# Seeding the semaphores behind first-trip waits and moving their thresholds across the four-layer graph kernel

A Trainium2 kernel in raw Bass, reviewed for correctness before it was run.

## The reference

~~~python
import numpy as np
import jax
import jax.numpy as jnp
def _softmax(x, axis=-1):
    return jax.nn.softmax(x, axis=axis)
def _gelu(x):
    return jax.nn.gelu(x, approximate=True)
def _silu(x):
    return jax.nn.silu(x)
def _sigmoid(x):
    return jax.nn.sigmoid(x)
def _layernorm(x, axis=-1, eps=1e-05):
    m = jnp.mean(x, axis=axis, keepdims=True)
    v = jnp.var(x, axis=axis, keepdims=True)
    return (x - m) / jnp.sqrt(v + eps)
def _scatter_add(tgt, idx, src, axis=0):
    return tgt.at[idx].add(src)
def _segment_sum(src, seg, n):
    return jax.ops.segment_sum(src, seg, n)
kernel_name = 'mk_adj_resnorm_d4_adj_r2_c964ce'
def setup_inputs(seed: int=0):
    np.random.seed(seed)
    _w = jnp.asarray
    def _rec_inputs():
        import jax
        import jax.numpy as jnp
        _gk = jax.random.key(seed)
        x = -0.0005207 + 1.001 * jax.random.normal(jax.random.fold_in(_gk, 1), (8192, 128), jnp.float32)
        _a = jax.random.bernoulli(jax.random.fold_in(_gk, 2), 0.000488281, (8192, 8192))
        _a = jnp.logical_or(_a, jnp.swapaxes(_a, -1, -2))
        _a = jnp.logical_or(_a, jnp.eye(8192, dtype=bool))
        adj = _a.astype(jnp.int32)
        return (x, adj)
    x, adj = _rec_inputs()
    def _L0_gnn_setup():
        import jax, jax.numpy as jnp
        import numpy as np
        NEG_INF = -9000000000000000.0
        key = jax.random.key(seed)
        k1, k2, k3, k4 = jax.random.split(key, 4)
        N, F = (4096, 128)
        node = jax.random.normal(k1, (N, F), dtype=jnp.float32)
        adj = jax.random.randint(k2, (N, N), 0, 2, dtype=jnp.int32)
        W = jax.random.normal(k3, (F, F), dtype=jnp.float32) * (1.0 / np.sqrt(F))
        a = jax.random.normal(k4, (2 * F, 1), dtype=jnp.float32) * (1.0 / np.sqrt(F))
        return {'node': node, 'adj': adj, 'W': W, 'a': a}
    _L0_gnn_all = _L0_gnn_setup()
    _L0_gnn_in = {k: v for k, v in _L0_gnn_all.items() if k in ('W', 'a')}
    del _L0_gnn_all
    def _L1_gnn_setup():
        import jax, jax.numpy as jnp
        import numpy as np
        N = 2048
        IN_F = 128
        OUT_F = 128
        HEADS = 4
        HEAD_DIM = OUT_F // HEADS
        ALPHA = 0.2
        NEG_INF = -9000000000000000.0
        LN_EPS = 1e-05
        key = jax.random.key(seed)
        k1, k2, k3, k4 = jax.random.split(key, 4)
        x = jax.random.normal(k1, (N, IN_F), dtype=jnp.float32)
        adj = jax.random.randint(k2, (N, N), 0, 2, dtype=jnp.int32)
        def xavier(k, shape, gain=1.414):
            fan_in, fan_out = (shape[0], shape[1])
            bound = gain * np.sqrt(6.0 / (fan_in + fan_out))
            return jax.random.uniform(k, shape, jnp.float32, -bound, bound)
        W = xavier(k3, (IN_F, OUT_F))
        a = xavier(k4, (2 * HEAD_DIM, 1))
        gamma = jnp.ones((OUT_F,), jnp.float32)
        beta = jnp.zeros((OUT_F,), jnp.float32)
        return {'x': x, 'adj': adj, 'W': W, 'a': a, 'gamma': gamma, 'beta': beta}
    _L1_gnn_all = _L1_gnn_setup()
    _L1_gnn_in = {k: v for k, v in _L1_gnn_all.items() if k in ('W', 'a', 'gamma', 'beta')}
    del _L1_gnn_all
    def _L2_gnn_setup():
        import jax, jax.numpy as jnp
        import numpy as np
        N = 8192
        D = 128
        key = jax.random.key(seed)
        k1, k2, k3, k4 = jax.random.split(key, 4)
        x = jax.random.normal(k1, (N, D), dtype=jnp.float32)
        adj = jax.random.randint(k2, (N, N), 0, 2, dtype=jnp.int32)
        W = jax.random.normal(k3, (D, D), dtype=jnp.float32) * 0.05
        b = jax.random.normal(k4, (D,), dtype=jnp.float32) * 0.05
        return {'x': x, 'adj': adj, 'W': W, 'b': b}
    _L2_gnn_all = _L2_gnn_setup()
    _L2_gnn_in = {k: v for k, v in _L2_gnn_all.items() if k in ('W', 'b')}
    del _L2_gnn_all
    def _L3_gnn_setup():
        import jax, jax.numpy as jnp
        import numpy as np
        N, F_IN, F_OUT = (4096, 128, 128)
        ALPHA = 0.2
        NEG = -9000000000000000.0
        key = jax.random.key(seed)
        k1, k2, k3, k4, k5 = jax.random.split(key, 5)
        h = jax.random.normal(k1, (N, F_IN), dtype=jnp.float32)
        adj = jax.random.randint(k2, (N, N), 0, 2, dtype=jnp.int32)
        W_w = jax.random.normal(k3, (F_IN, F_OUT), dtype=jnp.float32) / np.sqrt(F_IN)
        W_b = jax.random.normal(k4, (F_OUT,), dtype=jnp.float32) * 0.01
        a = jax.random.normal(k5, (2 * F_OUT, 1), dtype=jnp.float32) / np.sqrt(2 * F_OUT)
        return {'h': h, 'adj': adj, 'W_w': W_w, 'W_b': W_b, 'a': a}
    _L3_gnn_all = _L3_gnn_setup()
    _L3_gnn_in = {k: v for k, v in _L3_gnn_all.items() if k in ('W_w', 'W_b', 'a')}
    del _L3_gnn_all
    return {'x': x, 'adj': adj, 'L0_gnn_W': _L0_gnn_in['W'], 'L0_gnn_a': _L0_gnn_in['a'], 'L1_gnn_W': _L1_gnn_in['W'], 'L1_gnn_a': _L1_gnn_in['a'], 'L1_gnn_gamma': _L1_gnn_in['gamma'], 'L1_gnn_beta': _L1_gnn_in['beta'], 'L2_gnn_W': _L2_gnn_in['W'], 'L2_gnn_b': _L2_gnn_in['b'], 'L3_gnn_W_w': _L3_gnn_in['W_w'], 'L3_gnn_W_b': _L3_gnn_in['W_b'], 'L3_gnn_a': _L3_gnn_in['a']}
def reference(x, adj, L0_gnn_W, L0_gnn_a, L1_gnn_W, L1_gnn_a, L1_gnn_gamma, L1_gnn_beta, L2_gnn_W, L2_gnn_b, L3_gnn_W_w, L3_gnn_W_b, L3_gnn_a):
    import jax
    import jax.numpy as jnp
    def _L0_gnn_ref(node, adj, W, a):
        import jax, jax.numpy as jnp
        import numpy as np
        NEG_INF = -9000000000000000.0
        h = node @ W
        Fdim = W.shape[0]
        s1 = h @ a[:Fdim, 0]
        s2 = h @ a[Fdim:, 0]
        e = jax.nn.leaky_relu(s1[:, None] + s2[None, :], negative_slope=0.01)
        e = jnp.where(adj > 0, e, jnp.float32(NEG_INF))
        att = jax.nn.softmax(e, axis=1)
        return h + att @ node
    def _L1_gnn_ref(x, adj, W, a, gamma, beta):
        import jax, jax.numpy as jnp
        import numpy as np
        N = 2048
        IN_F = 128
        OUT_F = 128
        HEADS = 4
        HEAD_DIM = OUT_F // HEADS
        ALPHA = 0.2
        NEG_INF = -9000000000000000.0
        LN_EPS = 1e-05
        n = x.shape[0]
        h = (x @ W).reshape(n, HEADS, HEAD_DIM)
        a1 = a[:HEAD_DIM, 0]
        a2 = a[HEAD_DIM:, 0]
        s = jnp.einsum('nhd,d->nh', h, a1) + jnp.einsum('nhd,d->nh', h, a2)
        s = jnp.where(s >= 0, s, ALPHA * s)
        e = jnp.broadcast_to(s[:, :, None], (n, HEADS, n))
        mask = adj[:, None, :] > 0
        e = jnp.where(mask, e, NEG_INF)
        attn = jax.nn.softmax(e, axis=-1)
        h_prime = jnp.einsum('ihj,jhd->ihd', attn, h).reshape(n, OUT_F)
        mu = jnp.mean(h_prime, axis=-1, keepdims=True)
        var = jnp.var(h_prime, axis=-1, keepdims=True)
        out = (h_prime - mu) * jax.lax.rsqrt(var + LN_EPS) * gamma + beta
        return out
    def _L2_gnn_ref(x, adj, W, b):
        import jax, jax.numpy as jnp
        import numpy as np
        N = 8192
        D = 128
        a = (adj == 1).astype(x.dtype)
        deg = jnp.sum(a, axis=1, keepdims=True)
        agg = jnp.einsum('ij,jf->if', a, x) / deg
        return agg @ W.T + b
    def _L3_gnn_ref(h, adj, W_w, W_b, a):
        import jax, jax.numpy as jnp
        import numpy as np
        N, F_IN, F_OUT = (4096, 128, 128)
        ALPHA = 0.2
        NEG = -9000000000000000.0
        Wh = h @ W_w + W_b
        a1 = a[:F_OUT, 0]
        a2 = a[F_OUT:, 0]
        e = jax.nn.leaky_relu((Wh @ a1)[:, None] + (Wh @ a2)[None, :], negative_slope=ALPHA)
        attention = jnp.where(adj > 0, e, NEG)
        attention = jax.nn.softmax(attention, axis=1)
        h_prime = attention @ Wh
        return h_prime
    x = _layernorm(x + _L0_gnn_ref(x, adj, L0_gnn_W, L0_gnn_a), axis=-1)
    x = _layernorm(x + _L1_gnn_ref(x, adj, L1_gnn_W, L1_gnn_a, L1_gnn_gamma, L1_gnn_beta), axis=-1)
    x = _layernorm(x + _L2_gnn_ref(x, adj, L2_gnn_W, L2_gnn_b), axis=-1)
    x = _layernorm(x + _L3_gnn_ref(x, adj, L3_gnn_W_w, L3_gnn_W_b, L3_gnn_a), axis=-1)
    return x
_drawn_inputs = setup_inputs
def setup_inputs(seed=0):
    import zlib
    import numpy as np
    out = dict(_drawn_inputs(seed))
    spreads = {'L1_gnn_gamma': (1.0, 0.2), 'L1_gnn_beta': (0.0, 0.1)}
    factors = {'L3_gnn_W_b': 8.0}
    for name, (base, spread) in spreads.items():
        noise = np.random.default_rng([zlib.crc32(name.encode()), seed]).standard_normal(out[name].shape)
        drawn = base * np.exp(spread * noise) if base else spread * noise
        out[name] = jnp.asarray(drawn.astype(out[name].dtype))
    for name, factor in factors.items():
        out[name] = (out[name] * factor).astype(out[name].dtype)
    return out
~~~

## The kernel before

This version passed the check below.

~~~python
import concourse.bass as bass
from concourse import mybir
from contextlib import ExitStack
F32 = mybir.dt.float32
F16 = mybir.dt.float16
F8 = mybir.dt.float8e5
I32 = mybir.dt.int32
U8 = mybir.dt.uint8
ALU = mybir.AluOpType
ACT = mybir.ActivationFunctionType
AX = mybir.AxisListType
RMAX = bass.bass_isa.ReduceOp.max
P = 128
BW = 2048
BANK = 512
SLOTS = 4
CAP = 80.0
EPS = 1e-5
CODE_OF_1 = 60.0
SPLIT = 4096.0
def graph_layers(nc, x, x_t, adj, w0, w0_t, a0, w1, gamma, beta, w2_t, b2, w3, w3_t, a3, b3, out):
    N, D = x.shape
    NT = N // P
    NB = N // BW
    BT = BW // P
    NQ = NT // SLOTS
    BK = BW // BANK
    with ExitStack() as ctx:
        def sb(name, shape, dt):
            return ctx.enter_context(nc.sbuf_tensor(name, shape, dt))
        def sem(name):
            return ctx.enter_context(nc.semaphore(name))
        code_dram = nc.dram_tensor("code_dram", [NB * NT, P, BW], U8, kind="Internal").ap()
        x_in = sb("x_in", [P, NT, D], F32)
        x_cur = sb("x_cur", [P, NT, D], F32)
        shared = sb("shared", [P, NT * D], F32)
        w_row = shared[:, :]
        parts = shared[:, :].bitcast(F16).rearrange("p (h t d) -> p h t d", h=2, t=NT)
        adj_sb = sb("adj_sb", [P, SLOTS, BW], I32)
        prob = sb("prob", [P, SLOTS, BW], F32)
        mask = prob[:, :, :].rearrange("p s w -> p (s w)").bitcast(F16)[:, 0:SLOTS * BW].rearrange(
            "p (s w) -> p s w", s=SLOTS)
        code = sb("code", [P, SLOTS, BW], U8)
        code_f8 = code[:, :, :].bitcast(F8)
        sums_t = sb("sums_t", [P, BW], F32)
        res = sb("res", [P, BT, D], F32)
        sq = sb("sq", [P, BW], F32)
        sq3 = sq[:, :].rearrange("p (t d) -> p t d", d=D)
        x_t_sb = [sums_t[:, :], sq[:, :]]
        xs = sb("xs", [P, SLOTS, D], F32)
        ident = sb("ident", [P, P], F32)
        ones = sb("ones", [P, P], F32)
        inv_n = sb("inv_n", [P, 1], F32)
        eps_c = sb("eps_c", [P, 1], F32)
        fold_t = sb("fold_t", [P, P], F32)
        proj = [sb(f"proj{n}", [P, D], F32) for n in range(4)]
        w_raw = sb("w_raw", [P, 4, D], F32)
        w_tr = [prob[:, n, 0:D] for n in range(2)]
        gamma_b = sb("gamma_b", [P, D], F32)
        beta_b = sb("beta_b", [P, D], F32)
        a_cols = sb("a_cols", [P, 4], F32)
        b3_col = sb("b3_col", [P, 1], F32)
        b_rows = sb("b_rows", [1, 2, D], F32)
        b3_wide = prob[:, 2, 0:D]
        sv0 = sb("sv0", [P, 3], F32)
        sv3 = sb("sv3", [P, 2], F32)
        c3 = sb("c3", [P, 2], F32)
        s_nat = sb("s_nat", [P, NT, 3], F32)
        x_part = sb("x_part", [P, NB, D], F32)
        mean_row = sb("mean_row", [1, D], F32)
        t_col = sb("t_col", [P, 1], F32)
        s_max = sb("s_max", [P, 2], F32)
        w_log = sb("w_log", [P, NT], F32)
        s2_rel = sb("s2_rel", [P, NT], F32)
        w_nat = sb("w_nat", [P, NT], F32)
        r_nat = sb("r_nat", [P, NT], F32)
        v_nat = sb("v_nat", [P, NT], F32)
        v_mean = sb("v_mean", [P, NT], F32)
        den = sb("den", [P, 3, BT], F32)
        stat = sb("stat", [P, 4, BT], F32)
        acc = ctx.enter_context(nc.psum_tensor("acc", [P, BK, BANK], F32))
        epi = [ctx.enter_context(nc.psum_tensor(f"epi{n}", [P, BANK], F32)) for n in range(2)]
        tr_ps = ctx.enter_context(nc.psum_tensor("tr_ps", [P, BANK], F32))
        small = ctx.enter_context(nc.psum_tensor("small", [P, BANK], F32))
        DEN = small[:, 0:BT]
        SNAT = small[:, 16:16 + 3 * BT].rearrange("p (t c) -> p t c", c=3)
        ROW = small[0:1, 128:256]
        COL = small[:, 256:257]
        weights_in = sem("weights_in")
        x_loaded = sem("x_loaded")
        x_t_in = [sem(f"x_t_in{n}") for n in range(2)]
        consts_ready = sem("consts_ready")
        fold_ready = sem("fold_ready")
        fold_products = sem("fold_products")
        weights_ready = sem("weights_ready")
        h_ready = sem("h_ready")
        h_used = sem("h_used")
        s0_ready = sem("s0_ready")
        s0_used = sem("s0_used")
        dve_chain = sem("dve_chain")
        adj_in = [sem(f"adj_in{k}") for k in range(SLOTS)]
        adj_coded = sem("adj_coded")
        code_stored = [sem(f"code_stored{k}") for k in range(SLOTS)]
        out_stored = sem("out_stored")
        named = {}
        def of(layer, name):
            key = f"l{layer}_{name}"
            if key not in named:
                named[key] = sem(key)
            return named[key]
        LAYERS = (0, 1, 2, 3)
        ATTENTION = {0: 0.01, 3: 0.2}
        MEAN_ROWS = (0, 1, 3)
        LAYER_NORMS = {0: 1, 1: 2, 2: 1, 3: 1}
        S_NEXT = {2: 2}
        block = ctx.enter_context(nc.Block())
        @block.sync
        def _(sp):
            for dst, src in ((w_raw[:, 0, :], w0), (w_tr[0], w0_t), (w_raw[:, 1, :], w1), (w_raw[:, 2, :], w2_t),
                             (w_raw[:, 3, :], w3), (w_tr[1], w3_t), (a_cols[:, 0:2], a0), (a_cols[:, 2:4], a3),
                             (b3_col[:, :], b3.rearrange("(d a) -> d a", a=1)),
                             (b_rows[0:1, 0, :], b2.rearrange("(a d) -> a d", a=1)),
                             (b_rows[0:1, 1, :], b3.rearrange("(a d) -> a d", a=1)),
                             (gamma_b[:, :], gamma.partition_broadcast(P)),
                             (beta_b[:, :], beta.partition_broadcast(P))):
                sp.dma_start(dst, src).then_inc(weights_in, 16)
            for n in range(2):
                sp.dma_start(x_t_sb[n], x_t[:, n * BW:(n + 1) * BW]).then_inc(x_t_in[n], 16)
            sp.dma_start(x_in[:, :, :], x.rearrange("(t p) d -> p t d", p=P)).then_inc(x_loaded, 16)
            for n in range(2):
                sp.wait_ge(s0_ready, n + 1)
                sp.dma_start(x_t_sb[n], x_t[:, (n + 2) * BW:(n + 3) * BW]).then_inc(x_t_in[n], 16)
            for k in range(SLOTS):
                sp.dma_start(adj_sb[:, k, :], adj[k]).then_inc(adj_in[k], 16)
            with sp.Fori(1, NB * NQ) as q:
                for k in range(SLOTS):
                    sp.wait_ge(of(0, "prob_ready"), (q - 1) * SLOTS + (k + 1))
                    sp.wait_ge(adj_coded, (q - 1) * SLOTS + (k + 1))
                    sp.dma_start(adj_sb[:, k, :], adj[q * SLOTS + k]).then_inc(adj_in[k], 16)
            for k in range(SLOTS):
                sp.wait_ge(code_stored[k], 16 * NB * NQ)
            for layer in (1, 2, 3):
                for k in range(SLOTS):
                    if layer > 1:
                        sp.wait_ge(of(layer - 1, "prob_ready"), NB * NT)
                    sp.dma_start(code[:, k, :], code_dram[k]).then_inc(of(layer, f"code_in{k}"), 16)
                with sp.Fori(1, NB * NQ) as q:
                    for k in range(SLOTS):
                        sp.wait_ge(of(layer, "prob_ready"), (q - 1) * SLOTS + (k + 1))
                        sp.dma_start(code[:, k, :],
                                     code_dram[q * SLOTS + k]).then_inc(of(layer, f"code_in{k}"), 16)
        @block.gpsimd
        def _(pool):
            nc.gpsimd.memset(ones[:, :], 1.0).then_inc(consts_ready, 1)
            nc.gpsimd.memset(inv_n[:, :], 1.0 / N).then_inc(consts_ready, 1)
            nc.gpsimd.memset(eps_c[:, :], EPS).then_inc(consts_ready, 1)
            nc.gpsimd.memset(ident[:, :], 0.0).then_inc(consts_ready, 1)
            pool.wait_ge(consts_ready, 4)
            nc.gpsimd.affine_select(out=ident[:, :], in_=ident[:, :], compare_op=ALU.not_equal, fill=1.0, base=0,
                                    pattern=[[-1, P]], channel_multiplier=1).then_inc(consts_ready, 1)
            for layer in ATTENTION:
                pool.wait_ge(of(layer, "smax_ready"), 1)
                nc.gpsimd.partition_all_reduce(s_max[:, 1:2], s_max[:, 0:1], P, RMAX).then_inc(of(layer, "s_all"), 1)
        @block.scalar
        def _(act):
            def exps(layer):
                al = ATTENTION[layer]
                act.wait_ge(of(layer, "logs_ready"), 1)
                if layer:
                    act.wait_ge(of(layer - 1, "x_stored"), NB)
                nc.scalar.activation(w_nat[:, :], w_log[:, :], ACT.Exp).then_inc(of(layer, "exps_ready"), 1)
                nc.scalar.activation(r_nat[:, :], s2_rel[:, :], ACT.Exp, scale=1.0 - al)\
                    .then_inc(of(layer, "exps_ready"), 1)
                nc.scalar.activation(v_nat[:, :], s2_rel[:, :], ACT.Exp, scale=al)\
                    .then_inc(of(layer, "exps_ready"), 1)
            def row_copies(layer):
                with act.Fori(0, NT // 8) as g:
                    for n in range(2):
                        act.wait_ge(of(layer, "row_ready"), g * 2 + (n + 1))
                        nc.scalar.copy(w_row[:, bass.ds((g * 2 + n) * BANK, BANK)], epi[n][:, :])\
                            .then_inc(of(layer, "row_copied"), 1)
            def stationary(layer, j, k, count):
                act.wait_ge(of(layer, "prob_used"), count)
                src = x_in if layer == 0 else x_cur
                nc.scalar.activation(xs[:, k, 1:D], src[:, j, 1:D], ACT.Identity, scale=v_nat[:, j],
                                     bias=v_mean[:, j]).then_inc(of(layer, "xs_ready"), 1)
                nc.scalar.copy(xs[:, k, 0:1], v_nat[:, j]).then_inc(of(layer, "xs_ready"), 1)
            def epilogue(layer, ib):
                act.wait_ge(of(layer, "prob_used"), ib * NT + (NT + SLOTS))
                for b in range(BK):
                    nc.scalar.copy(sums_t[:, b * BANK:(b + 1) * BANK], acc[:, b, :])\
                        .then_inc(of(layer, "sums_ready"), 1)
                for n in range(LAYER_NORMS[layer]):
                    c = ib * LAYER_NORMS[layer] + (n + 1)
                    act.wait_ge(of(layer, "centered"), c)
                    nc.scalar.activation(sq3, res[:, :, :], ACT.Square).then_inc(of(layer, "squared"), 1)
                    act.wait_ge(of(layer, "var_ready"), c)
                    nc.scalar.activation(stat[:, 2, :], stat[:, 1, :], ACT.Sqrt, scale=1.0 / D, bias=eps_c[:, 0:1])\
                        .then_inc(of(layer, "std_ready"), 1)
                act.wait_ge(of(layer, "res_ready"), ib + 1)
                if layer == 3:
                    act.dma_start(out.rearrange("(b t p) d -> b p t d", p=P, t=BT)[ib], res[:, :, :])\
                        .then_inc(out_stored, 16)
                else:
                    nc.scalar.copy(x_cur[:, bass.ds(ib * BT, BT), :], res[:, :, :]).then_inc(of(layer, "x_stored"), 1)
                if layer in S_NEXT:
                    for g in range(BK):
                        act.wait_ge(of(layer, "tr_ready"), ib * BK + (g + 1))
                        nc.scalar.copy(sq[:, g * BANK:(g + 1) * BANK], tr_ps[:, :])\
                            .then_inc(of(layer, "tr_copied"), 1)
            for layer in LAYERS:
                if layer in ATTENTION:
                    exps(layer)
                    row_copies(layer)
                    act.wait_ge(of(layer, "bias_ready"), 1)
                    with act.Fori(0, NB) as ib:
                        with act.Fori(0, NQ) as q:
                            for k in range(SLOTS):
                                step = ib * NT + q * SLOTS + k
                                if layer == 0:
                                    act.wait_ge(adj_in[k], (ib * NQ + q) * 16 + 16)
                                    act.wait_ge(code_stored[k], (ib * NQ + q) * 16)
                                stationary(layer, bass.ds(q * SLOTS + k, 1), k, step + 1)
                                if layer == 0:
                                    nc.scalar.activation(code_f8[:, k, :], adj_sb[:, k, :], ACT.Relu, saturate=False)\
                                        .then_inc(adj_coded, 1)
                                if layer == 0:
                                    act.wait_ge(adj_coded, step + 1)
                                    act.dma_start(code_dram[step], code[:, k, :])\
                                        .then_inc(code_stored[k], 16)
                        epilogue(layer, ib)
                else:
                    act.wait_ge(of(layer - 1, "x_stored"), NB)
                    with act.Fori(0, NB) as ib:
                        nc.scalar.activation(parts[:, 0, bass.ds(ib * BT, BT), 1:D], x_cur[:, bass.ds(ib * BT, BT), 1:D],
                                             ACT.Copy, scale=SPLIT).then_inc(of(layer, "hi_ready"), 1)
                    with act.Fori(0, NB) as ib:
                        epilogue(layer, ib)
            act.wait_ge(out_stored, 16 * NB)
        @block.vector
        def _(dve):
            count = [0]
            def link(ins):
                count[0] += 1
                ins.then_inc(dve_chain, 1)
                dve.wait_ge(dve_chain, count[0])
            def prepare_weights():
                dve.wait_ge(consts_ready, 5)
                nc.vector.tensor_copy(fold_t[:, :], ident[:, :]).then_inc(fold_ready, 1)
                nc.vector.tensor_copy(proj[0][:, :], ident[:, :]).then_inc(fold_ready, 1)
                dve.wait_ge(fold_ready, 2)
                nc.vector.memset(fold_t[0:1, :], -1.0).then_inc(fold_ready, 1)
                nc.vector.memset(proj[0][:, 0:1], -1.0).then_inc(fold_ready, 1)
                dve.wait_ge(fold_ready, 4)
                nc.vector.memset(fold_t[0:1, 0:1], 0.0).then_inc(fold_ready, 1)
                nc.vector.memset(proj[0][0:1, 0:1], 0.0).then_inc(fold_ready, 1)
                dve.wait_ge(weights_in, 16 * 13)
                nc.vector.tensor_scalar(b3_wide, ones[:, :], b3_col[:, 0:1], None, ALU.mult).then_inc(fold_ready, 1)
                dve.wait_ge(fold_products, 1)
                link(nc.vector.tensor_scalar(proj[1][:, :], epi[0][:, 0:D], 1.0 / SPLIT, None, ALU.mult))
                link(nc.vector.tensor_scalar(proj[2][:, :], epi[0][:, D:2 * D], 1.0 / SPLIT, None, ALU.mult))
                link(nc.vector.tensor_copy(proj[3][:, :], epi[0][:, 2 * D:3 * D]))
                link(nc.vector.tensor_copy(proj[2][0:1, :], b_rows[0:1, 0, :]))
                link(nc.vector.tensor_copy(proj[3][0:1, :], b_rows[0:1, 1, :]))
                link(nc.vector.memset(sv0[:, 2:3], 1.0 / D))
                link(nc.vector.tensor_copy(sv0[:, 0:2], epi[1][:, 0:2]))
                link(nc.vector.tensor_copy(sv3[:, :], epi[1][:, 2:4]))
                nc.vector.tensor_copy(c3[:, :], epi[1][:, 4:6]).then_inc(weights_ready, 1)
            def first_products():
                dve.wait_ge(x_loaded, 16)
                for ib in range(NB):
                    for g in range(BK):
                        t = ib * BT + g * 4
                        dve.wait_ge(h_ready, ib * BK + g + 1)
                        nc.vector.tensor_tensor(x_cur[:, t:t + 4, :],
                                                epi[g % 2][:, :].rearrange("p (t d) -> p t d", d=D),
                                                x_in[:, t:t + 4, :], ALU.add).then_inc(h_used, 1)
                    dve.wait_ge(s0_ready, ib + 1)
                    nc.vector.tensor_copy(s_nat[:, ib * BT:(ib + 1) * BT, :], SNAT).then_inc(s0_used, 1)
                    nc.vector.tensor_reduce(x_part[:, ib, :], x_in[:, ib * BT:(ib + 1) * BT, :].rearrange("p t d -> p d t"),
                                            AX.X, ALU.add).then_inc(of(0, "sum_ready"), 1)
            def mean_row_copy(layer):
                if layer:
                    dve.wait_ge(of(layer, "col_ready"), 1)
                    nc.vector.tensor_copy(t_col[:, :], COL).then_inc(of(layer, "col_copied"), 1)
                dve.wait_ge(of(layer, "mean_product"), 1)
                if layer == 3:
                    nc.vector.tensor_tensor(mean_row[:, :], ROW, b_rows[0:1, 1, :], ALU.add)\
                        .then_inc(of(layer, "mean_ready"), 1)
                else:
                    nc.vector.tensor_copy(mean_row[:, :], ROW).then_inc(of(layer, "mean_ready"), 1)
            def attention_rows(layer):
                al = ATTENTION[layer]
                if layer == 0:
                    dve.wait_ge(s0_used, NB)
                else:
                    dve.wait_ge(of(2, "s_copied"), NB)
                    for c in range(2):
                        link(nc.vector.tensor_scalar(s_nat[:, :, c], s_nat[:, :, c], c3[:, c:c + 1], None, ALU.add))
                nc.vector.tensor_reduce(s_max[:, 0:1], s_nat[:, :, 1], AX.X, ALU.max)\
                    .then_inc(of(layer, "smax_ready"), 1)
                dve.wait_ge(of(layer, "s_all"), 1)
                link(nc.vector.tensor_scalar(w_log[:, :], s_nat[:, :, 0], s_max[:, 1:2], 1.0 - al, ALU.add, ALU.mult))
                link(nc.vector.tensor_scalar(w_log[:, :], w_log[:, :], CAP, None, ALU.min))
                nc.vector.tensor_scalar(s2_rel[:, :], s_nat[:, :, 1], s_max[:, 1:2], None, ALU.subtract)\
                    .then_inc(of(layer, "logs_ready"), 1)
                dve.wait_ge(of(layer, "exps_ready"), 3)
                with dve.Fori(0, NT // 8) as g:
                    for n in range(2):
                        dve.wait_ge(of(layer, "row_copied"), g * 2 + (n + 1))
                        for k in range(4):
                            t = bass.ds(g * 8 + (n * 4 + k), 1)
                            nc.vector.tensor_scalar(prob[:, k, n * P:(n + 1) * P], ident[:, :], w_nat[:, t], None,
                                                    ALU.mult).then_inc(of(layer, "diag_ready"), 1)
                if layer == 0:
                    nc.vector.scalar_tensor_tensor(v_mean[:, :], v_nat[:, :], -1.0, s_nat[:, :, 2], ALU.mult,
                                                   ALU.mult).then_inc(of(layer, "bias_ready"), 1)
                else:
                    nc.vector.memset(v_mean[:, :], 0.0).then_inc(of(layer, "bias_ready"), 1)
                dve.wait_ge(of(layer, "row_copied"), NT // 4 + 2)
                dve.wait_ge(of(layer, "exps_ready"), 3)
            CHAIN = {0: 6, 1: 13, 2: 5, 3: 6}
            def epilogue(layer, ib):
                done = [0]
                def tie(ins):
                    done[0] += 1
                    ins.then_inc(of(layer, "chain"), 1)
                    dve.wait_ge(of(layer, "chain"), ib * CHAIN[layer] + done[0])
                mean_rows = layer in MEAN_ROWS
                dve.wait_ge(of(layer, "sums_ready"), ib * BK + BK)
                if mean_rows:
                    nc.vector.tensor_scalar(sq[0:1, :], sums_t[0:1, :], 0.0, None, ALU.is_equal)\
                        .then_inc(of(layer, "zrow_ready"), 1)
                dve.wait_ge(of(layer, "den_ready"), ib + 1)
                if mean_rows:
                    tie(nc.vector.tensor_scalar(den[:, 0, :], DEN, 0.0, None, ALU.is_equal))
                    tie(nc.vector.tensor_tensor(den[:, 1, :], den[:, 0, :], DEN, ALU.add))
                else:
                    tie(nc.vector.tensor_copy(den[:, 1, :], DEN))
                tie(nc.vector.reciprocal(den[:, 2, :], den[:, 1, :]))
                if layer == 3:
                    dve.wait_ge(out_stored, ib * 16)
                else:
                    dve.wait_ge(of(layer, "x_stored"), ib)
                for g in range(BK):
                    dve.wait_ge(of(layer, "proj_ready"), ib * BK + (g + 1))
                    for k in range(4):
                        t = g * 4 + k
                        src = epi[g % 2][:, k * D:(k + 1) * D]
                        if layer == 1:
                            ins = nc.vector.tensor_scalar(res[:, t, :], src, den[:, 2, t:t + 1], None, ALU.mult)
                        else:
                            ins = nc.vector.scalar_tensor_tensor(
                                res[:, t, :], src, den[:, 2, t:t + 1],
                                x_cur[:, bass.ds(ib * BT + t, 1), :].rearrange("p a d -> p (a d)"), ALU.mult, ALU.add)
                    ins.then_inc(of(layer, "proj_read"), 1)
                dve.wait_ge(of(layer, "proj_read"), ib * BK + (BK + 2))
                norms = LAYER_NORMS[layer]
                for n in range(norms):
                    c = ib * norms + (n + 1)
                    tie(nc.vector.tensor_reduce(stat[:, 0, :], res[:, :, :], AX.X, ALU.add))
                    tie(nc.vector.tensor_scalar(stat[:, 0, :], stat[:, 0, :], -1.0 / D, None, ALU.mult))
                    nc.vector.tensor_tensor(res[:, :, :], res[:, :, :],
                                            stat[:, 0, :].unsqueeze(2).to_broadcast([P, BT, D]), ALU.add)\
                        .then_inc(of(layer, "centered"), 1)
                    dve.wait_ge(of(layer, "squared"), c)
                    nc.vector.tensor_reduce(stat[:, 1, :], sq3, AX.X, ALU.add).then_inc(of(layer, "var_ready"), 1)
                    dve.wait_ge(of(layer, "std_ready"), c)
                    tie(nc.vector.reciprocal(stat[:, 3, :], stat[:, 2, :]))
                    ins = nc.vector.tensor_tensor(res[:, :, :], res[:, :, :],
                                                  stat[:, 3, :].unsqueeze(2).to_broadcast([P, BT, D]), ALU.mult)
                    if n == norms - 1:
                        ins.then_inc(of(layer, "res_ready"), 1)
                    else:
                        tie(ins)
                        tie(nc.vector.tensor_tensor(res[:, :, :], res[:, :, :],
                                                    gamma_b[:, :].unsqueeze(1).to_broadcast([P, BT, D]), ALU.mult))
                        tie(nc.vector.tensor_tensor(res[:, :, :], res[:, :, :],
                                                    beta_b[:, :].unsqueeze(1).to_broadcast([P, BT, D]), ALU.add))
                        tie(nc.vector.tensor_tensor(res[:, :, :], res[:, :, :], x_cur[:, bass.ds(ib * BT, BT), :],
                                                    ALU.add))
                if layer + 1 in MEAN_ROWS:
                    dve.wait_ge(of(layer, "res_ready"), ib + 1)
                    nc.vector.tensor_reduce(x_part[:, bass.ds(ib, 1), :].rearrange("p a d -> p (a d)"),
                                            res[:, :, :].rearrange("p t d -> p d t"), AX.X, ALU.add)\
                        .then_inc(of(layer + 1, "sum_ready"), 1)
                if layer in S_NEXT:
                    dve.wait_ge(of(layer, "s_ready"), ib + 1)
                    nc.vector.tensor_copy(s_nat[:, bass.ds(ib * BT, BT), 0:2], SNAT[:, :, 0:2])\
                        .then_inc(of(layer, "s_copied"), 1)
                assert done[0] == CHAIN[layer], (layer, done[0])
            prepare_weights()
            first_products()
            for layer in LAYERS:
                if layer in ATTENTION:
                    mean_row_copy(layer)
                    attention_rows(layer)
                    raw = adj_sb if layer == 0 else code
                    raw_in = adj_in if layer == 0 else [of(3, f"code_in{k}") for k in range(SLOTS)]
                    with dve.Fori(0, NB) as ib:
                        with dve.Fori(0, NQ) as q:
                            for pair in range(0, SLOTS, 2):
                                step = ib * NT + q * SLOTS + pair
                                for k in range(pair, pair + 2):
                                    j = bass.ds(q * SLOTS + k, 1)
                                    dve.wait_ge(of(layer, "prob_used"), step + (k - pair + 1))
                                    nc.vector.tensor_scalar(prob[:, k, :], w_row[:, bass.ds(ib * BW, BW)], r_nat[:, j],
                                                            1.0, ALU.mult, ALU.max).then_inc(of(layer, "t_ready"), 1)
                                for k in range(pair, pair + 2):
                                    dve.wait_ge(of(layer, "t_ready"), step + (k - pair + 1))
                                    dve.wait_ge(raw_in[k], (ib * NQ + q) * 16 + 16)
                                    nc.vector.scalar_tensor_tensor(prob[:, k, :], raw[:, k, :], 0.0, prob[:, k, :],
                                                                   ALU.is_gt, ALU.mult)\
                                        .then_inc(of(layer, "prob_ready"), 1)
                        epilogue(layer, ib)
                else:
                    link(nc.vector.memset(parts[:, 0, :, 0:1], 1.0))
                    link(nc.vector.memset(parts[:, 1, :, 0:1], 0.0))
                    with dve.Fori(0, NB) as ib:
                        bt = bass.ds(ib * BT, BT)
                        dve.wait_ge(of(layer, "hi_ready"), ib + 1)
                        nc.vector.scalar_tensor_tensor(parts[:, 1, bt, 1:D], x_cur[:, bt, 1:D], SPLIT,
                                                       parts[:, 0, bt, 1:D], ALU.mult, ALU.subtract)\
                            .then_inc(of(layer, "lo_ready"), 1)
                    if layer == 1:
                        mean_row_copy(layer)
                    with dve.Fori(0, NB) as ib:
                        with dve.Fori(0, NQ) as q:
                            for k in range(SLOTS):
                                step = ib * NT + q * SLOTS + k
                                dve.wait_ge(of(layer, f"code_in{k}"), (ib * NQ + q) * 16 + 16)
                                dve.wait_ge(of(layer, "prob_used"), step + 1)
                                nc.vector.tensor_scalar(mask[:, k, :], code[:, k, :], 0.0 if layer == 1 else CODE_OF_1, None,
                                                        ALU.is_gt if layer == 1 else ALU.is_equal)\
                                    .then_inc(of(layer, "prob_ready"), 1)
                        epilogue(layer, ib)
        @block.tensor
        def _(pe):
            def prepare_weights():
                pe.wait_ge(weights_in, 16 * 13)
                pe.wait_ge(fold_ready, 7)
                for n in range(3):
                    nc.tensor.matmul(epi[0][:, n * D:(n + 1) * D], fold_t[:, :], w_raw[:, n + 1, :], start=True, stop=True)
                nc.tensor.matmul(epi[1][:, 0:2], w_tr[0], a_cols[:, 0:2], start=True, stop=True)
                nc.tensor.matmul(epi[1][:, 2:4], w_tr[1], a_cols[:, 2:4], start=True, stop=True)
                nc.tensor.matmul(epi[1][:, 4:6], b3_wide, a_cols[:, 2:4], start=True, stop=True)\
                    .then_inc(fold_products, 1)
                pe.wait_ge(weights_ready, 1)
            def first_products():
                for ib in range(NB):
                    n = ib % 2
                    pe.wait_ge(x_t_in[n], 16 * (ib // 2 + 1))
                    for g in range(BK):
                        if ib * BK + g >= 2:
                            pe.wait_ge(h_used, ib * BK + g - 1)
                        for k in range(4):
                            t = g * 4 + k
                            mm = nc.tensor.matmul(epi[g % 2][:, k * D:(k + 1) * D], x_t_sb[n][:, t * P:(t + 1) * P],
                                                  w_raw[:, 0, :], start=True, stop=True)
                        mm.then_inc(h_ready, 1)
                    if ib:
                        pe.wait_ge(s0_used, ib)
                    for t in range(BT):
                        mm = nc.tensor.matmul(SNAT[:, t, :], x_t_sb[n][:, t * P:(t + 1) * P], sv0[:, :],
                                              start=True, stop=True)
                    mm.then_inc(s0_ready, 1)
            def mean_products(layer):
                pe.wait_ge(of(layer, "sum_ready"), NB)
                if layer == 0:
                    pe.wait_ge(s0_used, NB)
                elif layer - 1 in S_NEXT:
                    pe.wait_ge(of(layer - 1, "s_copied"), NB)
                if layer == 0:
                    for b in range(NB):
                        mm = nc.tensor.matmul(ROW, inv_n[:, :], x_part[:, b, :], start=(b == 0), stop=(b == NB - 1))
                    mm.then_inc(of(0, "mean_product"), 1)
                    return
                for b in range(NB):
                    mm = nc.tensor.matmul(COL, x_part[:, b, :], inv_n[:, :], start=(b == 0), stop=(b == NB - 1))
                mm.then_inc(of(layer, "col_ready"), 1)
                pe.wait_ge(of(layer, "col_copied"), 1)
                nc.tensor.matmul(ROW, t_col[:, :], w_raw[:, layer, :], start=True, stop=True)\
                    .then_inc(of(layer, "mean_product"), 1)
            def row_products(layer):
                pe.sem_inc(of(layer, "row_copied"), 2)
                with pe.Fori(0, NT // 8) as g:
                    for n in range(2):
                        pe.wait_ge(of(layer, "row_copied"), g * 2 + (n + 1))
                        for k in range(4):
                            pe.wait_ge(of(layer, "diag_ready"), g * 8 + (n * 4 + k + 1))
                            mm = nc.tensor.matmul(epi[n][:, k * P:(k + 1) * P], ones[:, :], prob[:, k, n * P:(n + 1) * P],
                                                  start=True, stop=True)
                        mm.then_inc(of(layer, "row_ready"), 1)
            def epilogue(layer, ib):
                mean_rows = layer in MEAN_ROWS
                pe.wait_ge(of(layer, "sums_ready"), ib * BK + BK)
                if layer in S_NEXT:
                    pe.wait_ge(of(layer, "s_copied"), ib)
                for t in range(BT):
                    mm = nc.tensor.matmul(DEN[:, t:t + 1], sums_t[:, t * P:(t + 1) * P], ident[:, 0:1],
                                          start=True, stop=True)
                mm.then_inc(of(layer, "den_ready"), 1)
                if mean_rows:
                    pe.wait_ge(of(layer, "mean_ready"), 1)
                    pe.wait_ge(of(layer, "zrow_ready"), ib + 1)
                for g in range(BK):
                    pe.wait_ge(of(layer, "proj_read"), ib * BK + (g + 1))
                    for k in range(4):
                        t = g * 4 + k
                        o = epi[g % 2][:, k * D:(k + 1) * D]
                        mm = nc.tensor.matmul(o, sums_t[:, t * P:(t + 1) * P], proj[layer][:, :], start=True,
                                              stop=not mean_rows)
                        if mean_rows:
                            mm = nc.tensor.matmul(o, sq[0:1, t * P:(t + 1) * P], mean_row[:, :], start=False, stop=True)
                    mm.then_inc(of(layer, "proj_ready"), 1)
                if layer in S_NEXT:
                    pe.wait_ge(of(layer, "res_ready"), ib + 1)
                    for g in range(BK):
                        pe.wait_ge(of(layer, "tr_copied"), ib * BK + g)
                        for k in range(4):
                            mm = nc.tensor.transpose(tr_ps[:, k * P:(k + 1) * P], res[:, g * 4 + k, :], ident[:, :])
                        mm.then_inc(of(layer, "tr_ready"), 1)
                    pe.wait_ge(of(layer, "tr_copied"), ib * BK + BK)
                    for t in range(BT):
                        mm = nc.tensor.matmul(SNAT[:, t, 0:2], sq[:, t * P:(t + 1) * P], sv3[:, :], start=True, stop=True)
                    mm.then_inc(of(layer, "s_ready"), 1)
            def quad(layer, ib, q, first, last):
                for k in range(SLOTS):
                    step = ib * NT + q * SLOTS + k
                    pe.wait_ge(of(layer, "prob_ready"), step + 1)
                    start, stop = first and k == 0, last and k == SLOTS - 1
                    if layer in ATTENTION:
                        pe.wait_ge(of(layer, "xs_ready"), step * 2 + 2)
                        for b in range(BK):
                            mm = nc.tensor.matmul(acc[:, b, :], xs[:, k, :], prob[:, k, b * BANK:(b + 1) * BANK],
                                                  start=start, stop=stop)
                    else:
                        for h in range(2):
                            w = parts[:, h, bass.ds(q * SLOTS + k, 1), :].rearrange("p a d -> p (a d)")
                            for b in range(BK):
                                mm = nc.tensor.matmul(acc[:, b, :], w, mask[:, k, b * BANK:(b + 1) * BANK],
                                                      start=start and h == 0, stop=stop and h == 1)
                    mm.then_inc(of(layer, "prob_used"), 1)
            prepare_weights()
            first_products()
            for layer in LAYERS:
                if layer in MEAN_ROWS:
                    mean_products(layer)
                if layer in ATTENTION:
                    row_products(layer)
                else:
                    pe.wait_ge(of(layer, "lo_ready"), NB)
                pe.sem_inc(of(layer, "prob_used"), SLOTS)
                pe.sem_inc(of(layer, "proj_read"), 2)
                with pe.Fori(0, NB) as ib:
                    pe.wait_ge(of(layer, "sums_ready"), ib * BK)
                    quad(layer, ib, 0, True, False)
                    with pe.Fori(1, NQ - 1) as q:
                        quad(layer, ib, q, False, False)
                    quad(layer, ib, NQ - 1, False, True)
                    epilogue(layer, ib)
_LAYOUT = {
    "x": lambda i: i["x"],
    "x_t": lambda i: i["x"].T,
    "adj": lambda i: i["adj"].T.reshape(i["adj"].shape[1] // P, P, i["adj"].shape[0] // BW, BW)
    .transpose(2, 0, 1, 3).reshape(-1, P, BW),
    "w0": lambda i: i["L0_gnn_W"], "w0_t": lambda i: i["L0_gnn_W"].T,
    "a0": lambda i: i["L0_gnn_a"].reshape(2, -1).T,
    "w1": lambda i: i["L1_gnn_W"], "gamma": lambda i: i["L1_gnn_gamma"], "beta": lambda i: i["L1_gnn_beta"],
    "w2_t": lambda i: i["L2_gnn_W"].T, "b2": lambda i: i["L2_gnn_b"],
    "w3": lambda i: i["L3_gnn_W_w"], "w3_t": lambda i: i["L3_gnn_W_w"].T,
    "a3": lambda i: i["L3_gnn_a"].reshape(2, -1).T, "b3": lambda i: i["L3_gnn_W_b"],
}
def kernel(**inputs):
    import numpy as _np
    import concourse.bacc as _bacc
    from concourse import mybir as _mybir
    from concourse.bass_utils import run_bass_kernel_spmd as _run
    nc = _bacc.Bacc("TRN2", target_bir_lowering=False, num_devices=1)
    inputs = {name: _np.asarray(a) for name, a in inputs.items()}
    arrays, args = {}, []
    for name, lay in _LAYOUT.items():
        a = _np.ascontiguousarray(lay(inputs))
        arrays[f"in_{name}"] = a
        args.append(nc.dram_tensor(f"in_{name}", a.shape, _mybir.dt.from_np(a.dtype), kind="ExternalInput").ap())
    out = nc.dram_tensor("out_0", inputs["x"].shape, _mybir.dt.float32, kind="ExternalOutput").ap()
    graph_layers(nc, *args, out)
    r = _run(nc, [arrays], core_ids=[0])
    return r.results[0]["out_0"]
~~~

## The change

The kernel runs four graph layers with hand-placed semaphores, and several of its buffer-reuse waits had a threshold of zero on the first trip of a loop. This version gives each of those semaphores a starting credit with `sem_inc`, in the manner already used for `prob_used`, `proj_read` and `row_copied`. Every wait on such a semaphore is raised by the same credit. The data path, the buffers and the arithmetic stay as they were.

~~~diff
--- before.py
+++ after.py
@@ -137,9 +137,9 @@
                     sp.wait_ge(of(0, "prob_ready"), (q - 1) * SLOTS + (k + 1))
                     sp.wait_ge(adj_coded, (q - 1) * SLOTS + (k + 1))
                     sp.dma_start(adj_sb[:, k, :], adj[q * SLOTS + k]).then_inc(adj_in[k], 16)
             for k in range(SLOTS):
-                sp.wait_ge(code_stored[k], 16 * NB * NQ)
+                sp.wait_ge(code_stored[k], 16 * NB * NQ + 16)
             for layer in (1, 2, 3):
                 for k in range(SLOTS):
                     if layer > 1:
                         sp.wait_ge(of(layer - 1, "prob_ready"), NB * NT)
@@ -166,9 +166,9 @@
             def exps(layer):
                 al = ATTENTION[layer]
                 act.wait_ge(of(layer, "logs_ready"), 1)
                 if layer:
-                    act.wait_ge(of(layer - 1, "x_stored"), NB)
+                    act.wait_ge(of(layer - 1, "x_stored"), NB + 1)
                 nc.scalar.activation(w_nat[:, :], w_log[:, :], ACT.Exp).then_inc(of(layer, "exps_ready"), 1)
                 nc.scalar.activation(r_nat[:, :], s2_rel[:, :], ACT.Exp, scale=1.0 - al)\
                     .then_inc(of(layer, "exps_ready"), 1)
                 nc.scalar.activation(v_nat[:, :], s2_rel[:, :], ACT.Exp, scale=al)\
@@ -207,8 +207,10 @@
                     for g in range(BK):
                         act.wait_ge(of(layer, "tr_ready"), ib * BK + (g + 1))
                         nc.scalar.copy(sq[:, g * BANK:(g + 1) * BANK], tr_ps[:, :])\
                             .then_inc(of(layer, "tr_copied"), 1)
+            for k in range(SLOTS):
+                act.sem_inc(code_stored[k], 16)
             for layer in LAYERS:
                 if layer in ATTENTION:
                     exps(layer)
                     row_copies(layer)
@@ -218,9 +220,9 @@
                             for k in range(SLOTS):
                                 step = ib * NT + q * SLOTS + k
                                 if layer == 0:
                                     act.wait_ge(adj_in[k], (ib * NQ + q) * 16 + 16)
-                                    act.wait_ge(code_stored[k], (ib * NQ + q) * 16)
+                                    act.wait_ge(code_stored[k], (ib * NQ + q) * 16 + 16)
                                 stationary(layer, bass.ds(q * SLOTS + k, 1), k, step + 1)
                                 if layer == 0:
                                     nc.scalar.activation(code_f8[:, k, :], adj_sb[:, k, :], ACT.Relu, saturate=False)\
                                         .then_inc(adj_coded, 1)
@@ -229,15 +231,15 @@
                                     act.dma_start(code_dram[step], code[:, k, :])\
                                         .then_inc(code_stored[k], 16)
                         epilogue(layer, ib)
                 else:
-                    act.wait_ge(of(layer - 1, "x_stored"), NB)
+                    act.wait_ge(of(layer - 1, "x_stored"), NB + 1)
                     with act.Fori(0, NB) as ib:
                         nc.scalar.activation(parts[:, 0, bass.ds(ib * BT, BT), 1:D], x_cur[:, bass.ds(ib * BT, BT), 1:D],
                                              ACT.Copy, scale=SPLIT).then_inc(of(layer, "hi_ready"), 1)
                     with act.Fori(0, NB) as ib:
                         epilogue(layer, ib)
-            act.wait_ge(out_stored, 16 * NB)
+            act.wait_ge(out_stored, 16 * NB + 16)
         @block.vector
         def _(dve):
             count = [0]
             def link(ins):
@@ -293,9 +295,9 @@
                 al = ATTENTION[layer]
                 if layer == 0:
                     dve.wait_ge(s0_used, NB)
                 else:
-                    dve.wait_ge(of(2, "s_copied"), NB)
+                    dve.wait_ge(of(2, "s_copied"), NB + 1)
                     for c in range(2):
                         link(nc.vector.tensor_scalar(s_nat[:, :, c], s_nat[:, :, c], c3[:, c:c + 1], None, ALU.add))
                 nc.vector.tensor_reduce(s_max[:, 0:1], s_nat[:, :, 1], AX.X, ALU.max)\
                     .then_inc(of(layer, "smax_ready"), 1)
@@ -326,9 +328,9 @@
                     done[0] += 1
                     ins.then_inc(of(layer, "chain"), 1)
                     dve.wait_ge(of(layer, "chain"), ib * CHAIN[layer] + done[0])
                 mean_rows = layer in MEAN_ROWS
-                dve.wait_ge(of(layer, "sums_ready"), ib * BK + BK)
+                dve.wait_ge(of(layer, "sums_ready"), ib * BK + 2 * BK)
                 if mean_rows:
                     nc.vector.tensor_scalar(sq[0:1, :], sums_t[0:1, :], 0.0, None, ALU.is_equal)\
                         .then_inc(of(layer, "zrow_ready"), 1)
                 dve.wait_ge(of(layer, "den_ready"), ib + 1)
@@ -338,11 +340,11 @@
                 else:
                     tie(nc.vector.tensor_copy(den[:, 1, :], DEN))
                 tie(nc.vector.reciprocal(den[:, 2, :], den[:, 1, :]))
                 if layer == 3:
-                    dve.wait_ge(out_stored, ib * 16)
-                else:
-                    dve.wait_ge(of(layer, "x_stored"), ib)
+                    dve.wait_ge(out_stored, ib * 16 + 16)
+                else:
+                    dve.wait_ge(of(layer, "x_stored"), ib + 1)
                 for g in range(BK):
                     dve.wait_ge(of(layer, "proj_ready"), ib * BK + (g + 1))
                     for k in range(4):
                         t = g * 4 + k
@@ -391,8 +393,12 @@
                 assert done[0] == CHAIN[layer], (layer, done[0])
             prepare_weights()
             first_products()
             for layer in LAYERS:
+                if layer == 3:
+                    dve.sem_inc(out_stored, 16)
+                else:
+                    dve.sem_inc(of(layer, "x_stored"), 1)
                 if layer in ATTENTION:
                     mean_row_copy(layer)
                     attention_rows(layer)
                     raw = adj_sb if layer == 0 else code
@@ -468,9 +474,9 @@
                 pe.wait_ge(of(layer, "sum_ready"), NB)
                 if layer == 0:
                     pe.wait_ge(s0_used, NB)
                 elif layer - 1 in S_NEXT:
-                    pe.wait_ge(of(layer - 1, "s_copied"), NB)
+                    pe.wait_ge(of(layer - 1, "s_copied"), NB + 1)
                 if layer == 0:
                     for b in range(NB):
                         mm = nc.tensor.matmul(ROW, inv_n[:, :], x_part[:, b, :], start=(b == 0), stop=(b == NB - 1))
                     mm.then_inc(of(0, "mean_product"), 1)
@@ -492,11 +498,11 @@
                                                   start=True, stop=True)
                         mm.then_inc(of(layer, "row_ready"), 1)
             def epilogue(layer, ib):
                 mean_rows = layer in MEAN_ROWS
-                pe.wait_ge(of(layer, "sums_ready"), ib * BK + BK)
+                pe.wait_ge(of(layer, "sums_ready"), ib * BK + 2 * BK)
                 if layer in S_NEXT:
-                    pe.wait_ge(of(layer, "s_copied"), ib)
+                    pe.wait_ge(of(layer, "s_copied"), ib + 1)
                 for t in range(BT):
                     mm = nc.tensor.matmul(DEN[:, t:t + 1], sums_t[:, t * P:(t + 1) * P], ident[:, 0:1],
                                           start=True, stop=True)
                 mm.then_inc(of(layer, "den_ready"), 1)
@@ -515,13 +521,13 @@
                     mm.then_inc(of(layer, "proj_ready"), 1)
                 if layer in S_NEXT:
                     pe.wait_ge(of(layer, "res_ready"), ib + 1)
                     for g in range(BK):
-                        pe.wait_ge(of(layer, "tr_copied"), ib * BK + g)
+                        pe.wait_ge(of(layer, "tr_copied"), ib * BK + (g + 1))
                         for k in range(4):
                             mm = nc.tensor.transpose(tr_ps[:, k * P:(k + 1) * P], res[:, g * 4 + k, :], ident[:, :])
                         mm.then_inc(of(layer, "tr_ready"), 1)
-                    pe.wait_ge(of(layer, "tr_copied"), ib * BK + BK)
+                    pe.wait_ge(of(layer, "tr_copied"), ib * BK + (BK + 1))
                     for t in range(BT):
                         mm = nc.tensor.matmul(SNAT[:, t, 0:2], sq[:, t * P:(t + 1) * P], sv3[:, :], start=True, stop=True)
                     mm.then_inc(of(layer, "s_ready"), 1)
             def quad(layer, ib, q, first, last):
@@ -551,10 +557,14 @@
                 else:
                     pe.wait_ge(of(layer, "lo_ready"), NB)
                 pe.sem_inc(of(layer, "prob_used"), SLOTS)
                 pe.sem_inc(of(layer, "proj_read"), 2)
+                pe.sem_inc(of(layer, "sums_ready"), BK)
+                if layer in S_NEXT:
+                    pe.sem_inc(of(layer, "s_copied"), 1)
+                    pe.sem_inc(of(layer, "tr_copied"), 1)
                 with pe.Fori(0, NB) as ib:
-                    pe.wait_ge(of(layer, "sums_ready"), ib * BK)
+                    pe.wait_ge(of(layer, "sums_ready"), ib * BK + BK)
                     quad(layer, ib, 0, True, False)
                     with pe.Fori(1, NQ - 1) as q:
                         quad(layer, ib, q, False, False)
                     quad(layer, ib, NQ - 1, False, True)
~~~

## The check

The check is the build for the chip, then a run in the instruction-level simulator with its race detector on. The run must end, and the outputs must be finite and agree with the reference within bounds. The ways it can end:

A. it passes
B. a data race: two accesses to the same memory (SBUF, PSUM or DRAM) that nothing orders, a PSUM bank conflict among them
C. a semaphore race: a wait that different increments can meet, or an increment or clear that is not ordered with a wait and can change what the wait sees
D. deadlock or hang: instructions wait on each other for ever, whether the build finds the cycle, the simulator stops, or the run times out
E. NaN or inf turns up in an output or on the way
F. wrong values: finite, but they differ from the reference by more than the check allows
G. a read of memory that was never written or still holds another tile's data, or an access out of bounds
H. the build refuses the kernel: no space, an operand or instruction that the hardware rules do not allow, or a check of the builder such as low-precision accumulation
I. the chip stops the program with an error

## The review, before the run

The sizes are N=8192, so NT=64, NB=4, BT=16, NQ=16, BK=4 and SLOTS=4. Only semaphore arithmetic changes. The questions are whether each seed matches every wait on its semaphore, and whether each seed is ordered before the other increments.

**`sums_ready`, each layer.** PE seeds 4, and ACT adds 4 per trip.
- PE's loop head waits `ib * BK + BK`: 4, 8, 12, 16. PE's own seed meets the first.
- Both epilogues wait `ib * BK + 2 * BK`: 8 to 20. The total is 4+16=20.
- ACT's first copy waits for `prob_used` at 64+4. That needs matmuls which follow the seed in PE's program, so the seed always lands first.
- ACT cannot run a trip ahead, because the next trip needs DVE's `prob_ready` after its epilogue. No mixture of increments can meet 8 early.

**`x_stored`, layers 0 to 2.** DVE seeds 1 at the layer's top, once per layer and outside any `Fori`.
- DVE waits `ib + 1`, so trip 0 uses its own seed and trip 1 needs ACT's first copy. `res` is still protected from being overwritten.
- ACT waits `NB + 1` = 5 both in `exps` and in the branch for layers 1 and 2. The total is 1+4.
- ACT's increments follow `res_ready`, which DVE raises after the seed.

**`out_stored`.** DVE seeds 16 at layer 3.
- DVE waits `ib * 16 + 16`: 16, 32, 48, 64. ACT's last wait is `16 * NB + 16` = 80, which equals 16+64.
- Only one store is in flight at each reuse wait. The next store needs `res_ready`, which comes after DVE has waited for the earlier one. Partial DMA counts of a later store therefore cannot fill an earlier threshold.

**`code_stored[k]`.** ACT seeds 16 each before its layer loop.
- ACT waits `(ib * NQ + q) * 16 + 16`. The first trip takes 16 from the seed, and each later trip needs the previous store of that slot. One DMA per semaphore is in flight.
- SP waits 1024+16=1040, and 64 stores plus the seed give exactly 1040. SP overwrites `code` and reads `code_dram` only after that.

**`s_copied`, layer 2.** PE seeds 1.
- PE's epilogue waits `ib + 1`, so `SNAT` is reused only after DVE's copy.
- `mean_products(3)` and `attention_rows(3)` both wait `NB + 1` = 5, which equals 1+4.
- DVE increments after `s_ready`, which is after the seed.

**`tr_copied`, layer 2.** PE seeds 1.
- The waits are `ib * BK + (g + 1)`, then `ib * BK + (BK + 1)`. `tr_ps` is reused only after the preceding copy.
- All four transposed groups are in `sq` before the `SNAT` products: 5 at trip 0, 17 at the end, against a total of 17.
- ACT increments after `tr_ready`.

**Missed waits.** A search for every use of the six names finds no unshifted threshold. The first wait on each seeded semaphore is by the engine that seeds it, later in its program, so no seed can arrive late and deadlock.

**Mixed producers.** A seed by one engine followed by increments from another is the existing pattern `pe.sem_inc(of(layer, "proj_read"), 2)`, where DVE increments, and it passed. Increments above 1 through `sem_inc` also existed.

**Least trusted place.** `act.sem_inc(code_stored[k], 16)` and `dve.sem_inc(out_stored, 16)` put an engine increment on a semaphore that DMAs also raise. The Trainium skill, "DMA: Bandwidth & Descriptors", asks for a dedicated semaphore that is 0 at first DMA use. Here it is 16. The counts stay multiples of 16, and each seed is ordered before the first DMA: by ACT program order for `code_stored`, through `res_ready` for `out_stored`. A builder or simulator rule against mixing is the remaining exposure. Nothing shown enforces one.

**Safe and unchanged.** SBUF and PSUM layouts, bank use, start/stop flags, dtypes, initialisation and numerics are those of a version that passed. No ordering edge is weakened, since each threshold rises by exactly its seed. No new semaphores are created.

Chances: A 83%, B 2%, C 5%, D 3%, E 0.5%, F 1%, G 0.5%, H 4%, I 1%.

Forecast: A.

## The result

The version passed the check.

## Which parts matter

Each of these was run through the same check:

- the change without its part at lines 330 to 395 (from `dve.wait_ge(of(layer, "sums_ready"), ib * BK + BK)`) of the kernel before: failed with a data race ("RaceCondition: Single-core race (core 0) / WRITE(sums_t) without proper synchronization with prior op READ(sums_t) which is DVE instruction #239, but this WRITE is only synchronized with DVE instructions through #238. / Prior Instruction I-1046 : DVE TensorScalarPtr wait:S[l0_sums_ready]>=R[DVE_tmp_1043] out=[dt.float32@sq_set:[[2048, 1], [1, 2048]]] in=[dt.float32@sums_t_set:[[2048, 1], [1, 2048]], 0] op0=AluOpType.is_equal reverse0=False op1=AluOpType.bypass reverse1=False apply_transpose=False is_tensor_scalar_addr=False is_scalar_tensor_tensor=False ")
- the change without its part at lines 472 to 498 (from `pe.wait_ge(of(layer - 1, "s_copied"), NB)`) of the kernel before: failed with a data race ("RaceCondition: Single-core race (core 0) / WRITE(sums_t) without proper synchronization with prior op READ(sums_t) which is PE instruction #459, but this WRITE is only synchronized with PE instructions through #458. / Prior Instruction I-2520 :  PE Matmult wait:S[l0_sums_ready]>=R[PE_tmp_2357] out=[dt.float32@small_set:[[512, 128], [1, 1]]] in=[dt.float32@ident_set:[[128, 128], [1, 1]], dt.float32@sums_t_set:[[2048, 128], [1, 128]]] start_tensor_calc=True stop_tensor_calc=True tile_size=(128, 128) tile_position=(0, 0) ")
- the change without its part at lines 519 to 556 (from `pe.wait_ge(of(layer, "tr_copied"), ib * BK + g)`) of the kernel before: deadlocked ("DeadlockException: Deadlock detected! / simulate(): machine quiescent with 45 timeline(s) still parked — deadlock: /   core 0 I-1047: parked on SemWait { wait: SyncWait { sync_type: semaphore, id: 150, ant_name: Some("l0_sums_ready"), wait_mode: sem_ge_reg, wait_value: None, wait_reg: Some("DVE_tmp_1044") }, receive_overhead_ns: 7 }")

## Why

The change holds because each raised threshold rises by exactly the credit its semaphore is given. Every credit is also given once per layer or once per kernel, outside any `Fori`. With N = 8192 the trip counts are NB=4, NQ=16, BK=4 and SLOTS=4.

**`sums_ready`.** PE seeds 4 with `pe.sem_inc(of(layer, "sums_ready"), BK)`, and ACT's copies into `sums_t` add 4 per trip.
- PE's loop head waits for 4, 8, 12, 16. Its first value is PE's own credit. The later ones ask that ACT has copied `acc` out before it is restarted, which PE's epilogue wait of the trip before, at the same value, already ensures.
- The epilogues of DVE and PE wait `ib * BK + 2 * BK`, which is 8 at trip 0 and 20 at trip 3. The total is 4 + 16 = 20.

Three runs with a part left out decide this semaphore.

- **DVE's part restored to the old text.** Its wait at trip 0 is 4, which PE's seed alone meets. The `is_equal` then reads `sums_t` without waiting for ACT's copies. ACT's copy waits for `prob_used`, which reaches back only to DVE's last `prob_ready` of that trip, the instruction just before this read. The report fits: the write is ordered through DVE #238, and the unordered read is #239.
- **PE's epilogue part restored.** PE's own seed meets its wait of 4, and the first `DEN` product reads `sums_t` too early. The report names a matmul from `sums_t` and `ident` into `small`, #459, with order only through #458.
- **PE's seeds and loop-head wait restored.** At trip 0 PE's loop head asks for 0 and the products run. ACT makes its four copies, giving 4, and then waits for `centered`. DVE's epilogue stands at `sums_ready` >= 8, ahead of its `centered` increment, and PE's epilogue stands at 8 as well. The missing 4 could only come from ACT's next trip, so DVE waits for ACT and ACT waits for DVE. The report shows a parked wait on `l0_sums_ready` with a DVE register.

On `sums_ready` the slip had two outcomes. The seed without the matching shift opened a race; the shift without the seed deadlocked.

**The other semaphores, by count:**
- `x_stored`: DVE seeds 1. It waits `ib + 1` before rewriting `res`, and ACT waits `NB + 1` = 5 = 1 + 4.
- `out_stored`: DVE seeds 16. It waits `ib * 16 + 16`, and ACT ends at 80 = 16 + 64. DVE waits for each store before the next can be issued, so a later DMA's partial count cannot stand in for an earlier one.
- `code_stored[k]`: ACT seeds 16 and waits `(ib * NQ + q) * 16 + 16` before rewriting slot `k`. SP waits 1040 = 16 + 64 × 16.
- `s_copied`: PE seeds 1. The final waits are `NB + 1` = 5, by PE and by DVE.
- `tr_copied`: PE seeds 1. The last wait of trip 3 is 12 + 5 = 17 = 1 + 16.

Each of these seeds precedes the first ordinary increment. The order is program order on ACT for `code_stored`, and `res_ready`, `s_ready` or `tr_ready` for the rest.

**What the evidence does not settle.** The runs with parts left out removed several shifts together, and each reported trouble first at `sums_ready` in layer 0. No separate run isolates `x_stored`, `out_stored`, `code_stored`, `s_copied` or `tr_copied`; a mismatch on any one of them alone was not run. For these five, the passing run and the counts are the support.

## On a chip

The Trainium skill, "DMA: Bandwidth & Descriptors", says a DMA semaphore must be 0 at first DMA use, while `code_stored[k]` and `out_stored` stand at 16 when their first store is issued. The simulator accepted this, but nothing shown tells whether a chip run does. The thresholds, and the totals once a store has completed, stay multiples of 16, by the code.

## The review in hindsight

The forecast of A was right. The deciding step was to list every wait on each seeded semaphore, compute its first and last thresholds and compare the last with the total: 20 for `sums_ready`, 5 for `x_stored`, 80 for `out_stored`, 1040 for `code_stored[k]`, 5 for `s_copied`, 17 for `tr_copied`. It added the second half that counts alone do not give, that each seed comes before the first ordinary increment.

The search it reports, "A search for every use of the six names finds no unshifted threshold", is the step the runs with parts left out bear on most directly. The races reported with DVE's or PE's part restored were both at an unshifted `sums_ready` wait, and the run without PE's seeds deadlocked.

Its least trusted place was the mixing of engine seeds with DMA increments. The check raised nothing there, and the review had said that nothing shown enforced such a rule. It also pointed to `proj_read` as a seeded, cross-engine semaphore in the version that passed, which was good reason to keep C low.

## What to carry to other kernels

When a semaphore is given a starting credit, list every wait on it on every engine and raise each by the same amount. In the runs above a `sums_ready` wait left low was met by the credit itself and raced, while raised waits without the credit deadlocked. Compare the largest threshold with credit plus all increments. Check as well that the credit is ordered before the first ordinary increment and is given outside the loop. A credit on a semaphore that ACT's DMAs raise, like `code_stored[k]` and `out_stored` here, has the open question given under On a chip.
